# A change to a kernel

A Trainium2 kernel in Tile for eight cores. Each change is traced through the code before it is run; then its result is given, and at the end why.

## The kernel

This version passes the check below. Lines that stand in the diff are not repeated here, as marked.

~~~python
import concourse.bass as bass
from concourse import mybir
from concourse.libnrt import PhysicalAddress, get_dma_mask_from_physical, logical_to_physical_core_id
from concourse.masks import make_identity
BF = mybir.dt.bfloat16
F32 = mybir.dt.float32
OP = mybir.AluOpType
ACTF = mybir.ActivationFunctionType
AX = mybir.AxisListType.X
ENG = mybir.EngineType
NCH = 4
PIX = 16
C = 48
def input_shard_spec():
    return {"x": (("core_a", "core_b"), "hbm", None, None)}
def _phys(arm, r):
    base = arm.logical - arm.logical % 8
    return logical_to_physical_core_id(base + r, arm.node_id_4, trn_type="TRN2")
def fl(ap):
    return ap.rearrange("p a b -> p (a b)")
class K:
    pass
def prep_loads(tc, k, ins):
    nc = tc.nc
    p, g = k.const, nc.gpsimd
    k.wqkv_bf = p.tile([49, 144], BF, name="wqkv_bf")
    k.w1_bf = p.tile([49, 192], BF, name="w1_bf")
    k.gb = p.tile([49, 4], BF, name="gb")
    k.wp1 = p.tile([49, C], BF, name="wp1")
    k.b2t = p.tile([128, C], BF, name="b2t")
    k.w2a = p.tile([128, C], BF, name="w2a")
    k.w2r = p.tile([64, C], BF, name="w2r")
    k.brev = p.tile([64, 8, 45], BF, name="brev")
    q = nc.sync
    row = lambda ap: ap.unsqueeze(0)
    col = lambda ap: ap.unsqueeze(1)
    x = ins["x"]
    xv = x.rearrange("b h (s w) c -> s (b h) (w c)", s=2)
    n0 = PIX * C
    q.dma_start(out=k.xs[:, 0:PIX, :], in_=xv[:, :, 0:n0])
    a2 = nc.scalar
    a2.dma_start(out=k.wqkv_bf[0:48, :], in_=ins["L0_conv_qkv_w"][:, :])
    q.dma_start(out=k.gb[0:48, 0:1], in_=col(ins["L0_conv_norm1_g"][:]))
    a2.dma_start(out=k.gb[0:48, 1:2], in_=col(ins["L0_conv_norm1_b"][:]))
    q.dma_start(out=k.wqkv_bf[48:49, :], in_=row(ins["L0_conv_qkv_b"][:]))
    tab = ins["L0_conv_rel_bias_table"][:, :]
    w = 7 * 45 + 24
    src = bass.AP(tab.tensor, tab.offset, [[3, 8], [45, 8], [1, w]])
    q.dma_start(out=k.brev[:].rearrange("p a b -> p (a b)")[:, 0:w], in_=src)
    q.dma_start(out=k.xs[:, PIX:2 * PIX, :], in_=xv[:, :, n0:2 * n0])
    q.dma_start(out=k.xs[:, 2 * PIX:, :], in_=xv[:, :, 2 * n0:])
    q.dma_start(out=k.gb[0:48, 2:3], in_=col(ins["L0_conv_norm2_g"][:]))
    q.dma_start(out=k.gb[0:48, 3:4], in_=col(ins["L0_conv_norm2_b"][:]))
    q.dma_start(out=k.wp1[0:48, :], in_=ins["L0_conv_proj_w"][:, :])
    q.dma_start(out=k.wp1[48:49, :], in_=row(ins["L0_conv_proj_b"][:]))
    q.dma_start(out=k.b2t[:], in_=row(ins["L0_conv_fc2_b"][:]).broadcast_to([128, C]))
    q.dma_start(out=k.w1_bf[0:48, :], in_=ins["L0_conv_fc1_w"][:, :])
# ... lines 58 to 64 stand in the diff
    g.memset(k.cm[:], -1.0 / C)
    g.affine_select(out=k.cm[:], in_=k.cm[:], compare_op=OP.not_equal, fill=1.0 - 1.0 / C, base=0, pattern=[[-1, 64]], channel_multiplier=1)
    k.G = p.tile([49, 2, 2, 64], F32, name="G")
    g.memset(k.G[:], 0.0)
# ... lines 69 to 76 stand in the diff
    g.affine_select(out=jj[:], in_=jj[:], compare_op=OP.not_equal, fill=1.0, base=-63, pattern=[[0, 2], [1, 64]], channel_multiplier=1)
    k.AB = p.tile([128, 3, 2, 64], BF, name="AB")
# ... lines 79 to 152 stand in the diff
    px = slice(PIX * c0, PIX * c1)
    s1, ss = k.s1[:, px], k.ss[:, px]
    mu2 = w.tile([128, n], F32, name="mu2")
    v.tensor_scalar(out=s1, in0=s1, scalar1=1.0 / C, scalar2=None, op0=OP.mult)
# ... lines 157 to 204 stand in the diff
                t.matmul(S[64 * s:64 * s + 64, par, 0:384], lhsT=k.idb[r, r],
                         rhs=k.bias[r].rearrange("p h n -> p (h n)").unsqueeze(1).broadcast_to([64, 2, 192]), start=True, stop=False)
        for wi in range(2):
            for s in range(2):
                for par in range(2):
                    r = slice(64 * par, 64 * par + 64)
# ... lines 211 to 220 stand in the diff
                    for wp in range(2):
                        for s in range(2):
# ... lines 223 to 316 stand in the diff
    of = out.rearrange("b (q h) w c -> (b q) h w c", q=2)
    for arm in tc.SwitchCoreId([ENG.Pool, ENG.SP], n=256):
        rank = arm.logical % 8
        dst = _phys(arm, 0)
        pa = PhysicalAddress.from_phys(dst)
        if rank != 0:
            mask = get_dma_mask_from_physical(arm.pa.phys, dst)
            cc.remote_dma(out_ap=k.every[:, rank - 1, px, :].rearrange("p a b -> p (a b)"), in_ap=k.res[:, px, :].rearrange("p a b -> p (a b)"),
                          remote_sem=cc.sems[c], pid=pa.pnc, routing_id=pa.rid, dma_engine_mask=mask)
        else:
            if c == 0:
                cc.wait_entry_barrier(synchronizes=[k.every[:]])
            tot = sum(bin(get_dma_mask_from_physical(_phys(arm, s), dst)).count("1") for s in range(1, 8))
            cc.wait_inc(cc.sems[c], tot, acquire=[k.every[:, :, px, :]])
            nc.sync.dma_start(out=out.rearrange("b (q h) (s w) c -> (b q) s h (w c)", q=2, s=2)[0][:, :, PIX * c * C:(PIX * c + PIX) * C],
                              in_=k.res[:, px, :])
            for sd in range(2):
                nc.sync.dma_start(out=of[1:8, :, 64 * sd + PIX * c:64 * sd + PIX * c + PIX, :].rearrange("r h w c -> h r (w c)"),
                                  in_=k.every[64 * sd:64 * sd + 64, :, px, :].rearrange("p r w c -> p r (w c)"))
# ... lines 336 to 343 stand in the diff
        k.xn = p.tile([128, NCH, 8, 2, 64], BF, name="xn")
        k.res = p.tile([128, 64, C], BF, name="res")
        k.every = p.tile([128, 7, 64, C], BF, name="every")
        k.rl = p.tile([128, NCH, 2, 8, 3], F32, name="rl")
        k.s1 = p.tile([128, 64], F32, name="s1")
# ... lines 349 to 444 stand in the diff
~~~

## The check

Each version is built for the chip and then run in the instruction-level simulator with its race detector on. The run must end, and the outputs must be finite and agree with the reference within bounds. A version can fail by a data race, a semaphore race, a deadlock, NaN or inf, wrong values, a read of memory that it has not written, or a refusal by the build. The simulator fills memory that was never written with NaN and refuses most reads of bytes that still belong to an earlier tile. Tile gives a tile its slot at its first write; tiles of one tag take their slots in the order in which the code first writes them, while other ready work may be reordered; a deadlock over slots is found when the kernel is built.

## Change 1, to the kernel above

~~~diff
--- before.py
+++ after.py
@@ -58,7 +58,7 @@
     q.dma_start(out=k.w1_bf[48:49, :], in_=row(ins["L0_conv_fc1_b"][:]))
     q.dma_start(out=k.w2a[:, :], in_=ins["L0_conv_fc2_w"][0:128, :])
     q.dma_start(out=k.w2r[:, :], in_=ins["L0_conv_fc2_w"][128:192, :])
-def prep_compute(tc, k):
+def setup(tc, k):
     nc = tc.nc
     p, v, g, t, a = k.const, nc.vector, nc.gpsimd, nc.tensor, nc.scalar
     k.cm = p.tile([64, 64], F32, name="cm")
@@ -69,8 +69,6 @@
     g.memset(k.G[32:49, :, :, 48:49], 1.0)
     k.idb = p.tile([128, 128], BF, name="idb")
     make_identity(nc, k.idb[:])
-    k.mhalf = p.tile([128, 8], F32, name="mhalf")
-    g.memset(k.mhalf[:], -0.5)
     g.memset(k.xn[:].rearrange("p c j a e -> p (c j a) e")[:, :, 48:64], 1.0)
     jj = p.tile([64, 2, 64], BF, name="jj")
     g.memset(jj[:], 0.0)
@@ -79,74 +77,96 @@
     g.memset(k.AB[:], 0.0)
     k.wvb = p.tile([128, 2, C], BF, name="wvb")
     g.memset(k.wvb[:], 0.0)
-    for i in range(2):
+    for i in range(3):
         g.memset(k.vt[i][:, :, :, 16:17], 1.0)
         g.memset(k.ot[i][:, :, :, :, 48:64], 1.0)
         g.memset(k.x2n[i][:, :, :, 48:64], 1.0)
-    wqkv = p.tile([49, 144], F32, name="wqkv")
-    a.copy(out=wqkv[:], in_=k.wqkv_bf[:])
-    scale_rows(tc, k, 0)
-    ps = k.psm.tile([128, 512], F32, name="pm")
-    t.matmul(ps[:, 0:C], lhsT=fl(k.G[:, 0, :, :]), rhs=wqkv[:, 96:144], start=True, stop=True)
-    ps2 = k.pss.tile([128, 2, 512], F32, name="S")
-    for i in range(6):
-        t.matmul(ps2[0:16, i // 3, 128 * (i % 3):128 * (i % 3) + 128], lhsT=wqkv[:, 16 * i:16 * i + 16], rhs=fl(k.G[:, 0, :, :]), start=True, stop=True)
-    wT = p.tile([16, 2, 3, 2, 64], F32, name="wT")
-    a.copy(out=wT[:].rearrange("p a b c d -> p a (b c d)"), in_=ps2[0:16, :, 0:384])
-    for h in range(2):
-        a.copy(out=k.wvb[64 * h:64 * h + 64, h, :], in_=ps[64 * h:64 * h + 64, 0:C])
-    ps3 = k.psm.tile([128, 512], F32, name="pm")
-    for h in range(3):
-        t.matmul(ps3[:, 64 * h:64 * h + 64], lhsT=fl(wT[:, 0, h, :, :]), rhs=wT[:, 1, h, 0, :], start=True, stop=True)
-    for h in range(2):
-        a.activation(out=k.AB[64 * h:64 * h + 64, :, h, :], in_=ps3[64 * h:64 * h + 64, 0:192].rearrange("p (h c) -> p h c", h=3),
-                     func=ACTF.Copy, scale=0.25)
-    pb = k.psm.tile([128, 512], F32, name="pm")
-    t.matmul(pb[:, 0:192].rearrange("p (i e) -> p i e", i=8), lhsT=fl(jj[:]), rhs=k.brev[:, :, 0:24], start=True, stop=True)
-    a.copy(out=k.bias[:].rearrange("p h (i j) -> p i j h", i=8), in_=pb[:, 0:192].rearrange("p (i j h) -> p i j h", i=8, j=8))
+    k.jj = jj
+    for n, shape in (("w1q", [128, 2, 128]), ("w1b", [128, 2, 64]), ("wpx", [128, 2, C + 1]), ("w2b", [128, 2, C])):
+        setattr(k, n, p.tile(shape, BF, name=n))
+        g.memset(getattr(k, n)[:], 0.0)
+class Prep:
+    def __init__(self, tc, k):
+        self.tc, self.k, self.nc = tc, k, tc.nc
+        p = k.const
+        self.wqkv = p.tile([49, 144], F32, name="wqkv")
+        self.wq = p.tile([16, 3, 64], F32, name="wq")
+        self.wk = p.tile([16, 3, 64], F32, name="wk")
+        self.w1 = p.tile([49, 192], F32, name="w1")
+    def pG(self, e):
+        scale_rows(self.tc, self.k, 0)
+    def pw(self, e):
+        self.nc.scalar.copy(out=self.wqkv[:], in_=self.k.wqkv_bf[:])
+    def pm1(self, e):
+        k, t = self.k, self.nc.tensor
+        self.ps = k.psm.tile([128, 512], F32, name="pm")
+        t.matmul(self.ps[:, 0:C], lhsT=fl(k.G[:, 0, :, :]), rhs=self.wqkv[:, 96:144], start=True, stop=True)
+        self.ps2 = k.pss.tile([128, 2, 512], F32, name="S")
+        for i in range(6):
+            t.matmul(self.ps2[0:16, i // 3, 64 * (i % 3):64 * (i % 3) + 64], lhsT=self.wqkv[:, 16 * i:16 * i + 16], rhs=k.G[:, 0, 0, :],
+                     start=True, stop=True)
+    def pq(self, e):
+        self.nc.scalar.copy(out=self.wq[:].rearrange("p a b -> p (a b)"), in_=self.ps2[0:16, 0, 0:192])
+    def pk(self, e):
+        self.nc.vector.tensor_copy(out=self.wk[:].rearrange("p a b -> p (a b)"), in_=self.ps2[0:16, 1, 0:192])
+    def pm2(self, e):
+        self.ps3 = self.k.psm.tile([128, 512], F32, name="pm")
+        for i in range(2):
+            for h in range(3):
+                self.nc.tensor.matmul(self.ps3[64 * i:64 * i + 64, 64 * h:64 * h + 64], lhsT=self.wq[:, h, :], rhs=self.wk[:, h, :], start=True, stop=True)
+    def pa0(self, e):
+        self.nc.scalar.activation(out=self.k.AB[0:64, :, 0, :], in_=self.ps3[0:64, 0:192].rearrange("p (h c) -> p h c", h=3), func=ACTF.Copy, scale=0.25)
+    def pa1(self, e):
+        self.nc.vector.tensor_scalar(out=self.k.AB[64:128, :, 1, :], in0=self.ps3[64:128, 0:192].rearrange("p (h c) -> p h c", h=3), scalar1=0.25,
+                                     scalar2=None, op0=OP.mult)
+    def pv(self, e):
+        for h in range(2):
+            self.nc.scalar.copy(out=self.k.wvb[64 * h:64 * h + 64, h, :], in_=self.ps[64 * h:64 * h + 64, 0:C])
+    def pm3(self, e):
+        k = self.k
+        self.pb_ = k.psm.tile([128, 512], F32, name="pm")
+        self.nc.tensor.matmul(self.pb_[:, 0:192].rearrange("p (i e) -> p i e", i=8), lhsT=fl(k.jj[:]), rhs=k.brev[:, :, 0:24], start=True, stop=True)
+    def pb(self, e):
+        self.nc.scalar.copy(out=self.k.bias[:].rearrange("p h (i j) -> p i j h", i=8),
+                            in_=self.pb_[:, 0:192].rearrange("p (i j h) -> p i j h", i=8, j=8))
+    def pm4a(self, e):
+        k, v = self.k, self.nc.vector
+        scale_rows(self.tc, k, 1)
+        v.tensor_copy(out=self.w1[:], in_=k.w1_bf[:])
+        rs = k.const.tile([49, 1], F32, name="rs")
+        v.tensor_reduce(out=rs[:], in_=k.wp1[:], op=OP.add, axis=AX)
+        for h in range(2):
+            r = slice(64 * h, 64 * h + 49)
+            v.tensor_copy(out=k.wpx[r, h, 0:C], in_=k.wp1[:])
+            v.tensor_scalar(out=k.wpx[r, h, C:C + 1], in0=rs[:], scalar1=1.0 / C, scalar2=None, op0=OP.mult)
+            v.tensor_copy(out=k.w2b[64 * h:64 * h + 64, h, :], in_=k.w2r[:])
+    def pm4(self, e):
+        k = self.k
+        self.ps4 = k.psm.tile([128, 512], F32, name="pm")
+        self.nc.tensor.matmul(self.ps4[:, 0:192], lhsT=fl(k.G[:, 1, :, :]), rhs=self.w1[:], start=True, stop=True)
+    def pm4b(self, e):
+        k, v = self.k, self.nc.vector
+        for h in range(2):
+            s = slice(64 * h, 64 * h + 64)
+            v.tensor_copy(out=k.w1q[s, h, :], in_=self.ps4[s, 0:128])
+            v.tensor_copy(out=k.w1b[s, h, :], in_=self.ps4[s, 128:192])
 def scale_rows(tc, k, n):
     v = tc.nc.vector
     gf = k.const.tile([48, 2], F32, name="gf%d" % n)
     v.tensor_copy(out=gf[:], in_=k.gb[0:48, 2 * n:2 * n + 2])
     v.tensor_scalar(out=k.G[0:48, n, :, 0:48], in0=k.cm[0:48, 0:48].unsqueeze(1).broadcast_to([48, 2, 48]), scalar1=gf[:, 0:1], scalar2=None, op0=OP.mult)
     v.tensor_copy(out=k.G[0:48, n, :, 48:49], in_=gf[:, 1:2].unsqueeze(1).broadcast_to([48, 2, 1]))
-def prep_mlp(tc, k):
-    nc = tc.nc
-    p, v, t, g = k.const, nc.vector, nc.tensor, nc.gpsimd
-    scale_rows(tc, k, 1)
-    w1 = p.tile([49, 192], F32, name="w1")
-    v.tensor_copy(out=w1[:], in_=k.w1_bf[:])
-    ps = k.psm.tile([128, 512], F32, name="pm")
-    t.matmul(ps[:, 0:192], lhsT=fl(k.G[:, 1, :, :]), rhs=w1[:], start=True, stop=True)
-    k.w1q = p.tile([128, 2, 128], BF, name="w1q")
-    k.w1b = p.tile([128, 2, 64], BF, name="w1b")
-    k.wpx = p.tile([128, 2, C + 1], BF, name="wpx")
-    k.w2b = p.tile([128, 2, C], BF, name="w2b")
-    for w in (k.w1q, k.w1b, k.wpx, k.w2b):
-        g.memset(w[:], 0.0)
-    rs = p.tile([49, 1], F32, name="rs")
-    v.tensor_reduce(out=rs[:], in_=k.wp1[:], op=OP.add, axis=AX)
-    for h in range(2):
-        s = slice(64 * h, 64 * h + 64)
-        v.tensor_copy(out=k.w1q[s, h, :], in_=ps[s, 0:128])
-        v.tensor_copy(out=k.w1b[s, h, :], in_=ps[s, 128:192])
-        r = slice(64 * h, 64 * h + 49)
-        v.tensor_copy(out=k.wpx[r, h, 0:C], in_=k.wp1[:])
-        v.tensor_scalar(out=k.wpx[r, h, C:C + 1], in0=rs[:], scalar1=1.0 / C, scalar2=None, op0=OP.mult)
-        v.tensor_copy(out=k.w2b[s, h, :], in_=k.w2r[:])
 def rsqrt(tc, out, x):
     a = tc.nc.scalar
     a.activation(out=x, in_=x, func=ACTF.Ln)
     a.activation(out=out, in_=x, func=ACTF.Exp, scale=-0.5)
 def ln1_stats(tc, k, c, sq_only=False):
-    v, a = tc.nc.vector, tc.nc.scalar
+    a = tc.nc.scalar
     cx = slice(PIX * c, PIX * c + PIX)
     if sq_only:
         k.sq[c] = k.sqp.tile([128, PIX, C], F32, name="sq")
         a.activation(out=k.sq[c][:], in_=k.xs[:, cx, :], func=ACTF.Square)
         return
-    v.tensor_reduce(out=k.s1[:, cx], in_=k.xs[:, cx, :], op=OP.add, axis=AX)
-    v.tensor_reduce(out=k.ss[:, cx], in_=k.sq[c][:], op=OP.add, axis=AX)
 def ln1_rstd(tc, k, c0, c1):
     v, w = tc.nc.vector, k.work
     n = (c1 - c0) * PIX
@@ -157,48 +177,54 @@
     v.tensor_tensor(out=mu2[:], in0=s1, in1=s1, op=OP.mult)
     v.tensor_scalar(out=ss, in0=ss, scalar1=1.0 / C, scalar2=1e-5, op0=OP.mult, op1=OP.add)
     v.tensor_tensor(out=ss, in0=ss, in1=mu2[:], op=OP.subtract)
-    rsqrt(tc, k.rstd[:, px], ss)
+def ln1_rsqrt(tc, k, c0, c1):
+    px = slice(PIX * c0, PIX * c1)
+    rsqrt(tc, k.rstd[:, px], k.ss[:, px])
 def ln1_scale(tc, k, c, eng):
     cx = slice(PIX * c, PIX * c + PIX)
     eng.tensor_tensor(out=k.xn[:, c].rearrange("p j a e -> p a j e")[:, :, :, 0:C],
                       in0=k.xs[:, cx, :].rearrange("p (a j) e -> p a j e", a=2),
                       in1=k.rstd[:, cx].rearrange("p (a j) -> p a j", a=2).unsqueeze(3).broadcast_to([128, 2, 8, C]), op=OP.mult)
+def evac(nc, e, out, in_):
+    if e == "ACT":
+        nc.scalar.copy(out=out, in_=in_)
+    else:
+        nc.vector.tensor_copy(out=out, in_=in_)
 class Chunk:
     def __init__(self, tc, k, c):
         self.tc, self.k, self.c, self.nc = tc, k, c, tc.nc
-    def T(self):
-        k, t, v = self.k, self.nc.tensor, self.nc.vector
-        pT = k.pst.tile([128, 8, 128], BF, name="pb")
+        self.vt, self.o, self.x2n = k.vt[c % 3], k.ot[c % 3], k.x2n[c % 3]
+        self.py, self.pv, self.Sp, self.Xs, self.Hp, self.Zp, self.sq = {}, {}, {}, {}, {}, {}, {}
+    def get(self, name, shape, dt=BF):
+        if not hasattr(self, name):
+            setattr(self, name, self.k.work.tile(shape, dt, name=name))
+        return getattr(self, name)
+    def T(self, e):
+        k, t = self.k, self.nc.tensor
+        self.pT = k.pst.tile([128, 8, 128], BF, name="pb")
         for j in range(8):
-            t.transpose(pT[:, j, :], fl(k.xn[:, self.c, j]), k.idb[:])
-        xT = k.work.tile([128, 8, 2, 8, 8], BF, name="xT")
-        pTv = pT[:].rearrange("p j (s w i) -> p s w j i", s=2, w=8)
-        for sd in range(2):
-            v.tensor_copy(out=xT[:, :, sd], in_=pTv[:, sd])
+            t.transpose(self.pT[:, j, :], fl(k.xn[:, self.c, j]), k.idb[:])
+    def xT(self, e, sd):
+        xT = self.get("xTt", [128, 8, 2, 8, 8])
+        evac(self.nc, e, xT[:, :, sd], self.pT[:].rearrange("p j (s w i) -> p s w j i", s=2, w=8)[:, sd])
         self.xTw = xT[:].rearrange("p w s j i -> p w (s j i)")
-        self.y = k.work.tile([128, 3, 8, 2, 64], BF, name="y")
-        self.PT = k.work.tile([128, 2, 8, 3, 64], BF, name="PT")
-        self.vt, self.o, self.x2n = k.vt[self.c % 2], k.ot[self.c % 2], k.x2n[self.c % 2]
-    def Y(self, hf, onact):
-        k, t, v, a = self.k, self.nc.tensor, self.nc.vector, self.nc.scalar
-        ws = slice(4 * hf, 4 * hf + 4)
-        for h in range(3):
-            py = k.psm.tile([128, 512], F32, name="pm")
-            t.matmul(py[:], lhsT=fl(k.AB[:, h, :, :]), rhs=self.xTw[:, ws, :], start=True, stop=True)
-            o = self.y[:, h, ws].rearrange("p a b c -> p (a b c)")
-            if onact[h]:
-                a.copy(out=o, in_=py[:])
-            else:
-                v.tensor_copy(out=o, in_=py[:])
-    def V(self, hf):
-        k, t, v = self.k, self.nc.tensor, self.nc.vector
-        pv = k.psm.tile([128, 512], F32, name="pm")
+    def Y(self, e, hf, h):
+        k = self.k
+        self.py[hf, h] = k.psm.tile([128, 512], F32, name="pm")
+        self.nc.tensor.matmul(self.py[hf, h][:], lhsT=fl(k.AB[:, h, :, :]), rhs=self.xTw[:, 4 * hf:4 * hf + 4, :], start=True, stop=True)
+    def ye(self, e, hf, h):
+        y = self.get("y", [128, 3, 8, 2, 64])
+        evac(self.nc, e, y[:, h, 4 * hf:4 * hf + 4].rearrange("p a b c -> p (a b c)"), self.py[hf, h][:])
+    def V(self, e, hf):
+        k = self.k
+        self.pv[hf] = k.psm.tile([128, 512], F32, name="pm")
         for w4 in range(4):
-            t.matmul(pv[:, 96 * w4:96 * w4 + 96], lhsT=self.xTw[:, 4 * hf + w4, :], rhs=k.wvb[:], start=True, stop=True)
-        v.tensor_copy(out=self.vt[:, 8 * hf:8 * hf + 8, :, 0:16], in_=pv[:, 0:384].rearrange("p (a h d) -> p a h d", a=8, h=3))
-    def S(self, gr):
-        k, t, a = self.k, self.nc.tensor, self.nc.scalar
-        S = k.pss.tile([128, 2, 512], F32, name="S")
+            self.nc.tensor.matmul(self.pv[hf][:, 96 * w4:96 * w4 + 96], lhsT=self.xTw[:, 4 * hf + w4, :], rhs=k.wvb[:], start=True, stop=True)
+    def ve(self, e, hf):
+        evac(self.nc, e, self.vt[:, 8 * hf:8 * hf + 8, :, 0:16], self.pv[hf][:, 0:384].rearrange("p (a h d) -> p a h d", a=8, h=3))
+    def S(self, e, gr):
+        k, t = self.k, self.nc.tensor
+        S = self.Sp[gr] = k.pss.tile([128, 2, 512], F32, name="S")
         for par in range(2):
             r = slice(64 * par, 64 * par + 64)
             for s in range(2):
@@ -211,10 +237,12 @@
                     wr = 2 * gr + wi
                     t.matmul(S[64 * s:64 * s + 64, par, 192 * wi:192 * wi + 192], lhsT=self.xTw[r, wr, 64 * s:64 * s + 64],
                              rhs=self.y[r, :, wr, s, :].rearrange("p h (j i) -> p h i j", j=8), start=False, stop=(wi == 1))
-        a.activation(out=self.PT[:, :, 2 * gr:2 * gr + 2].rearrange("p a w h n -> p a (w h n)"), in_=S[:, :, 0:384], func=ACTF.Exp)
-    def AV(self):
-        k, t, v = self.k, self.nc.tensor, self.nc.vector
-        Os = [k.psm.tile([128, 512], F32, name="pm") for s in range(2)]
+    def ex(self, e, gr):
+        PT = self.get("PT", [128, 2, 8, 3, 64])
+        self.nc.scalar.activation(out=PT[:, :, 2 * gr:2 * gr + 2].rearrange("p a w h n -> p a (w h n)"), in_=self.Sp[gr][:, :, 0:384], func=ACTF.Exp)
+    def AV(self, e):
+        k, t = self.k, self.nc.tensor
+        self.Os = [k.psm.tile([128, 512], F32, name="pm") for s in range(2)]
         for w4 in range(4):
             for par in range(2):
                 for h in range(3):
@@ -223,94 +251,114 @@
                             r = slice(64 * s, 64 * s + 64)
                             wr = 2 * w4 + wp
                             b = (w4 * 2 + par) * 51 + h * 17
-                            t.matmul(Os[s][64 * wp:64 * wp + 64, b:b + 17], lhsT=self.PT[r, par, wr, h, :], rhs=self.vt[r, 2 * wr + par, h, :],
+                            t.matmul(self.Os[s][64 * wp:64 * wp + 64, b:b + 17], lhsT=self.PT[r, par, wr, h, :], rhs=self.vt[r, 2 * wr + par, h, :],
                                      start=True, stop=True)
-        for s in range(2):
-            Ov = Os[s][:, 0:408].rearrange("p (a h d) -> p a h d", a=8, h=3)
-            rl = k.rl[:, self.c, s]
-            v.reciprocal(out=rl, in_=Ov[:, :, :, 16])
-            v.tensor_tensor(out=self.o[:, s].rearrange("p a b e -> p (a b) e")[:, :, 0:48].rearrange("p a (h d) -> p a h d", h=3),
-                            in0=Ov[:, :, :, 0:16], in1=rl.unsqueeze(3).broadcast_to([128, 8, 3, 16]), op=OP.mult)
-    def OT(self):
-        k, t, v = self.k, self.nc.tensor, self.nc.vector
-        pO = k.pst.tile([128, 8, 128], BF, name="pb")
+    def rc(self, e, s):
+        self.nc.vector.reciprocal(out=self.k.rl[:, self.c, s], in_=self.Os[s][:, 0:408].rearrange("p (a h d) -> p a h d", a=8, h=3)[:, :, :, 16])
+    def nm(self, e, s):
+        self.nc.vector.tensor_tensor(out=self.o[:, s].rearrange("p a b e -> p (a b) e")[:, :, 0:48].rearrange("p a (h d) -> p a h d", h=3),
+                                     in0=self.Os[s][:, 0:408].rearrange("p (a h d) -> p a h d", a=8, h=3)[:, :, :, 0:16],
+                                     in1=self.k.rl[:, self.c, s].unsqueeze(3).broadcast_to([128, 8, 3, 16]), op=OP.mult)
+    def OT(self, e):
+        k, t = self.k, self.nc.tensor
+        self.pO = k.pst.tile([128, 8, 128], BF, name="pb")
         for s in range(2):
             for w4 in range(4):
-                t.transpose(pO[:, 4 * s + w4, :], fl(self.o[:, s, w4]), k.idb[:])
-        OT = k.work.tile([128, 8, 128], BF, name="OT")
-        v.tensor_copy(out=OT[:], in_=pO[:])
-        self.OTv = fl(OT[:]).rearrange("p (t j) -> p j t", j=8)
-        self.ss = k.work.tile([128, 2, 2, 4], F32, name="ss2")
-        self.mu = k.work.tile([128, 2, 2, 4], F32, name="mu")
-        self.rstd = k.work.tile([128, 2, 2, 4], F32, name="rstd2")
-        self.x1 = k.work.tile([128, 2, 2, 4, C], F32, name="x1")
-    def X(self, jh):
-        k, t, v, a, c = self.k, self.nc.tensor, self.nc.vector, self.nc.scalar, self.c
+                t.transpose(self.pO[:, 4 * s + w4, :], fl(self.o[:, s, w4]), k.idb[:])
+    def oe(self, e):
+        o = self.get("OTt", [128, 8, 128])
+        evac(self.nc, e, o[:], self.pO[:])
+        self.OTv = fl(o[:]).rearrange("p (t j) -> p j t", j=8)
+    def X(self, e, jh):
+        k = self.k
+        X = k.psm.tile([128, 512], F32, name="pm")
+        Xf = self.Xs[jh] = X[:, 0:392].rearrange("p (a b e) -> p a b e", a=2, b=4)
+        for j in range(4):
+            self.nc.tensor.matmul(Xf[:, :, j, :], lhsT=self.OTv[:, 4 * jh + j], rhs=k.wpx[:], start=True, stop=True)
+    def x1(self, e, jh):
+        k, v, c = self.k, self.nc.vector, self.c
         js = slice(4 * jh, 4 * jh + 4)
-        X = k.psm.tile([128, 512], F32, name="pm")
-        Xf = X[:, 0:392].rearrange("p (a b e) -> p a b e", a=2, b=4)
-        for j in range(4):
-            t.matmul(Xf[:, :, j, :], lhsT=self.OTv[:, 4 * jh + j], rhs=k.wpx[:], start=True, stop=True)
+        x1, mu = self.get("x1t", [128, 2, 2, 4, C], F32), self.get("mu", [128, 2, 2, 4], F32)
         xsv = k.xs[:].rearrange("p (w j) e -> p w j e", j=8)
         s1v = k.s1[:].rearrange("p (w j) -> p w j", j=8)
-        v.tensor_tensor(out=self.x1[:, jh], in0=Xf[:, :, :, 0:C], in1=xsv[:, 2 * c:2 * c + 2, js, :], op=OP.add)
-        v.tensor_tensor(out=self.mu[:, jh], in0=Xf[:, :, :, C], in1=s1v[:, 2 * c:2 * c + 2, js], op=OP.add)
-        self.sq = getattr(self, "sq", {})
-        self.sq[jh] = k.work.tile([128, 2, 4, C], F32, name="sq2")
-    def SQ(self, jh):
-        k, v, a = self.k, self.nc.vector, self.nc.scalar
-        a.activation(out=self.sq[jh][:], in_=self.x1[:, jh], func=ACTF.Square)
-        v.tensor_reduce(out=self.ss[:, jh], in_=self.sq[jh][:], op=OP.add, axis=AX)
-    def R(self, onact):
-        k, v, g = self.k, self.nc.vector, self.nc.gpsimd
+        Xf = self.Xs[jh]
+        v.tensor_tensor(out=x1[:, jh], in0=Xf[:, :, :, 0:C], in1=xsv[:, 2 * c:2 * c + 2, js, :], op=OP.add)
+        v.tensor_tensor(out=mu[:, jh], in0=Xf[:, :, :, C], in1=s1v[:, 2 * c:2 * c + 2, js], op=OP.add)
+    def sq2(self, e, jh):
+        self.sq[jh] = self.k.work.tile([128, 2, 4, C], F32, name="sq2")
+        if e == "ACT":
+            self.nc.scalar.activation(out=self.sq[jh][:], in_=self.x1t[:, jh], func=ACTF.Square)
+        else:
+            self.nc.gpsimd.tensor_tensor(out=self.sq[jh][:], in0=self.x1t[:, jh], in1=self.x1t[:, jh], op=OP.mult)
+    def rd(self, e, jh):
+        self.nc.vector.tensor_reduce(out=self.get("ss", [128, 2, 2, 4], F32)[:, jh], in_=self.sq[jh][:], op=OP.add, axis=AX)
+    def flat(self):
         f = lambda x: x[:].rearrange("p a b c -> p (a b c)")
-        v.tensor_scalar(out=f(self.ss), in0=f(self.ss), scalar1=1.0 / C, scalar2=1e-5, op0=OP.mult, op1=OP.add)
-        v.tensor_tensor(out=f(self.mu), in0=f(self.mu), in1=f(self.mu), op=OP.mult)
-        v.tensor_tensor(out=f(self.ss), in0=f(self.ss), in1=f(self.mu), op=OP.subtract)
-        if onact:
-            rsqrt(self.tc, f(self.rstd), f(self.ss))
+        return f(self.ss), f(self.mu), f(self.get("rstd", [128, 2, 2, 4], F32))
+    def Rd(self, e):
+        v = self.nc.vector
+        ss, mu, y = self.flat()
+        v.tensor_tensor(out=mu, in0=mu, in1=mu, op=OP.mult)
+        v.tensor_scalar(out=ss, in0=ss, scalar1=1.0 / C, scalar2=1e-5, op0=OP.mult, op1=OP.add)
+        v.tensor_tensor(out=ss, in0=ss, in1=mu, op=OP.subtract)
+    def Ra(self, e):
+        ss, mu, y = self.flat()
+        if e == "ACT":
+            rsqrt(self.tc, y, ss)
+            return
+        v = self.nc.vector
+        self.Rd(e)
+        I32 = mybir.dt.int32
+        v.tensor_scalar(out=y.bitcast(I32), in0=ss.bitcast(I32), scalar1=1, scalar2=None, op0=OP.logical_shift_right)
+        v.tensor_scalar(out=y.bitcast(I32), in0=y.bitcast(I32), scalar1=-1, scalar2=0x5F3759DF, op0=OP.mult, op1=OP.add)
+        for _ in range(3):
+            v.scalar_tensor_tensor(out=mu, in0=y, scalar=-0.5, in1=y, op0=OP.mult, op1=OP.mult)
+            v.tensor_tensor(out=mu, in0=mu, in1=ss, op=OP.mult)
+            v.scalar_tensor_tensor(out=y, in0=mu, scalar=1.5, in1=y, op0=OP.add, op1=OP.mult)
+    def xn(self, e, jh):
+        js = slice(4 * jh, 4 * jh + 4)
+        (self.nc.vector if e == "DVE" else self.nc.gpsimd).tensor_tensor(
+            out=self.x2n[:, js, :, 0:C].rearrange("p j a e -> p a j e"), in0=self.x1t[:, jh],
+            in1=self.rstd[:, jh].unsqueeze(3).broadcast_to([128, 2, 4, C]), op=OP.mult)
+    def b2(self, e):
+        x1f = self.x1t[:].rearrange("p a b c e -> p (a b c) e")
+        self.nc.gpsimd.tensor_tensor(out=x1f, in0=x1f, in1=self.k.b2t[:].unsqueeze(1).broadcast_to([128, PIX, C]), op=OP.add)
+    def N(self, e, jh):
+        k = self.k
+        if jh == 0:
+            self.pN = k.pst.tile([128, 8, 128], BF, name="pb")
+        for j in range(4 * jh, 4 * jh + 4):
+            self.nc.tensor.transpose(self.pN[:, j, :], fl(self.x2n[:, j]), k.idb[:])
+    def ne(self, e, jh):
+        js = slice(4 * jh, 4 * jh + 4)
+        evac(self.nc, e, self.get("x2T", [128, 8, 128])[:, js, :], self.pN[:, js, :])
+    def H1(self, e, jh):
+        k = self.k
+        H = self.Hp[jh] = k.pss.tile([128, 2, 512], F32, name="S")
+        for q in range(2):
+            self.nc.tensor.matmul(H[:, q, :], lhsT=k.w1q[:, q, :], rhs=self.x2T[:, 4 * jh:4 * jh + 4, :], start=True, stop=True)
+    def g1(self, e, jh):
+        self.nc.scalar.activation(out=self.get("G1", [128, 2, 2, 512])[:, jh], in_=self.Hp[jh][:], func=ACTF.Gelu)
+    def H2(self, e):
+        k = self.k
+        H = self.Hp[2] = k.pss.tile([128, 2, 512], F32, name="S")
         for jh in range(2):
-            if not onact:
-                g.tensor_tensor(out=f(self.rstd)[:, 8 * jh:8 * jh + 8], in0=f(self.ss)[:, 8 * jh:8 * jh + 8], in1=k.mhalf[:], op=OP.pow)
-            js = slice(4 * jh, 4 * jh + 4)
-            g.tensor_tensor(out=self.x2n[:, js, :, 0:C].rearrange("p j a e -> p a j e"), in0=self.x1[:, jh],
-                            in1=self.rstd[:, jh].unsqueeze(3).broadcast_to([128, 2, 4, C]), op=OP.mult)
-        x1f = self.x1[:].rearrange("p a b c e -> p (a b c) e")
-        g.tensor_tensor(out=x1f, in0=x1f, in1=k.b2t[:].unsqueeze(1).broadcast_to([128, PIX, C]), op=OP.add)
-    def N(self):
-        k, v, t = self.k, self.nc.vector, self.nc.tensor
-        pT = k.pst.tile([128, 8, 128], BF, name="pb")
-        self.x2T = k.work.tile([128, 8, 128], BF, name="x2T")
-        for j in range(8):
-            t.transpose(pT[:, j, :], fl(self.x2n[:, j]), k.idb[:])
-        v.tensor_copy(out=self.x2T[:], in_=pT[:])
-        self.G1 = k.work.tile([128, 2, 2, 512], BF, name="G1")
-        self.G2 = k.work.tile([128, 2, 512], BF, name="G2")
-    def H1(self, jh):
-        k, t, a = self.k, self.nc.tensor, self.nc.scalar
-        js = slice(4 * jh, 4 * jh + 4)
-        H = k.pss.tile([128, 2, 512], F32, name="S")
-        for q in range(2):
-            t.matmul(H[:, q, :], lhsT=k.w1q[:, q, :], rhs=self.x2T[:, js, :], start=True, stop=True)
-        a.activation(out=self.G1[:, jh], in_=H[:], func=ACTF.Gelu)
-    def H2(self):
-        k, t, a = self.k, self.nc.tensor, self.nc.scalar
-        H = k.pss.tile([128, 2, 512], F32, name="S")
-        for jh in range(2):
-            t.matmul(H[:, jh, :], lhsT=fl(k.w1b[:]), rhs=self.x2T[:, 4 * jh:4 * jh + 4, :], start=True, stop=True)
-        a.activation(out=self.G2[:], in_=H[:], func=ACTF.Gelu)
-    def Z(self, jh):
-        k, t, v, c = self.k, self.nc.tensor, self.nc.vector, self.c
-        rsv = k.res[:].rearrange("p (w j) e -> p w j e", j=8)
-        js = slice(4 * jh, 4 * jh + 4)
+            self.nc.tensor.matmul(H[:, jh, :], lhsT=fl(k.w1b[:]), rhs=self.x2T[:, 4 * jh:4 * jh + 4, :], start=True, stop=True)
+    def g2(self, e):
+        self.nc.scalar.activation(out=self.get("G2", [128, 2, 512])[:], in_=self.Hp[2][:], func=ACTF.Gelu)
+    def Z(self, e, jh):
+        k, t = self.k, self.nc.tensor
         Y = k.psm.tile([128, 512], F32, name="pm")
-        Yf = Y[:, 0:384].rearrange("p (a b e) -> p a b e", a=2, b=4)
+        Yf = self.Zp[jh] = Y[:, 0:384].rearrange("p (a b e) -> p a b e", a=2, b=4)
         for j in range(4):
             ts = slice(128 * j, 128 * j + 128)
             t.matmul(Yf[:, :, j, :], lhsT=self.G2[:, jh, ts], rhs=k.w2b[:], start=(j == 0), stop=False)
             for q in range(2):
                 t.matmul(Yf[:, q, j, :], lhsT=self.G1[:, jh, q, ts], rhs=k.w2a[:], start=False, stop=(j == 3 and q == 1))
-        v.tensor_tensor(out=rsv[:, 2 * c:2 * c + 2, js, :], in0=Yf, in1=self.x1[:, jh], op=OP.add)
+    def re(self, e, jh):
+        c = self.c
+        rsv = self.k.res[:].rearrange("p (w j) e -> p w j e", j=8)
+        self.nc.vector.tensor_tensor(out=rsv[:, 2 * c:2 * c + 2, 4 * jh:4 * jh + 4, :], in0=self.Zp[jh], in1=self.x1t[:, jh], op=OP.add)
 def ship(tc, k, cc, c, out):
     nc = tc.nc
     px = slice(PIX * c, PIX * c + PIX)
@@ -336,8 +384,8 @@
 def kernel(tc, ins, outs):
     nc = tc.nc
     k = K()
-    with tc.sbuf_pool(name="const", bufs=1) as k.const, tc.sbuf_pool(name="work", bufs=2) as k.work, \
-            tc.sbuf_pool(name="sqp", bufs=4) as k.sqp, \
+    with tc.sbuf_pool(name="const", bufs=1) as k.const, tc.sbuf_pool(name="work", bufs=3) as k.work, \
+            tc.sbuf_pool(name="sqp", bufs=2) as k.sqp, \
             tc.psum_pool(name="pss", bufs=2) as k.pss, tc.psum_pool(name="psm", bufs=3) as k.psm, tc.psum_pool(name="pst", bufs=1) as k.pst:
         p = k.const
         k.xs = p.tile([128, 64, C], BF, name="xs")
@@ -349,96 +397,84 @@
         k.ss = p.tile([128, 64], F32, name="ss")
         k.rstd = p.tile([128, 64], F32, name="rstd")
         k.bias = p.tile([128, 3, 64], BF, name="bias")
-        k.vt = [p.tile([128, 16, 3, 17], BF, name="vt%d" % i) for i in range(2)]
-        k.ot = [p.tile([128, 2, 4, 2, 64], BF, name="ot%d" % i) for i in range(2)]
-        k.x2n = [p.tile([128, 8, 2, 64], BF, name="x2n%d" % i) for i in range(2)]
+        k.vt = [p.tile([128, 16, 3, 17], BF, name="vt%d" % i) for i in range(3)]
+        k.ot = [p.tile([128, 2, 4, 2, 64], BF, name="ot%d" % i) for i in range(3)]
+        k.x2n = [p.tile([128, 8, 2, 64], BF, name="x2n%d" % i) for i in range(3)]
         prep_loads(tc, k, ins)
         with tc.collective(replica_groups=[list(range(8))], shared_outs=[k.every[:]], sems=NCH) as cc:
             k.sq = {}
+            setup(tc, k)
             ch = [Chunk(tc, k, c) for c in range(NCH)]
             with tc.manual_schedule(engines={ENG.PE, ENG.DVE, ENG.Activation}):
                 body(tc, k, cc, ch, outs[0])
+ORDER = """
+s1_0:DVE sq0:ACT pG:DVE pw:ACT ss_0:DVE pm1:PE sq1:ACT pm3:PE rs0d:DVE sq2:ACT pk:DVE ss_1:DVE rs0a:ACT pb:ACT pv:ACT pq:ACT sc0:DVE sq3:ACT
+pm2:PE s1_1:DVE T.0:PE pa0:ACT pa1:DVE xT0.0:ACT pm4a:DVE xT1.0:ACT Y01.0:PE ss_3:DVE Y00.0:PE ye01.0:ACT Y10.0:PE ss_2:DVE ye00.0:ACT
+V1.0:PE ye10.0:ACT Y12.0:PE rs1d:DVE ve1.0:ACT Y02.0:PE ye12.0:DVE rs1a:ACT pm4:PE ye02.0:ACT s1_3:DVE sc1:POOL Y11.0:PE S1.0:PE ye11.0:ACT
+pm4b:DVE S0.0:PE ex1.0:ACT V0.0:PE T.1:PE ve0.0:ACT S2.0:PE s1_2:DVE xT0.1:ACT ex2.0:ACT xT1.1:DVE rs2d:DVE V0.1:PE ex0.0:ACT V1.1:PE
+Y10.1:PE ve0.1:DVE S3.0:PE rs2a:ACT ye10.1:DVE ve1.1:ACT Y02.1:PE sc3:POOL ex3.0:ACT Y01.1:PE ye02.1:DVE Y12.1:PE ye01.1:ACT ye12.1:DVE
+Y11.1:PE sc2:POOL Y00.1:PE ye11.1:ACT T.3:PE ye00.1:DVE AV.0:PE xT0.3:ACT xT1.3:ACT S3.1:PE rc1.0:DVE V0.3:PE rc0.0:DVE ex3.1:ACT nm1.0:DVE
+T.2:PE nm0.0:DVE Y01.3:PE ve0.3:ACT S0.1:PE xT0.2:DVE ye01.3:ACT xT1.2:DVE Y11.3:PE ex0.1:ACT Y02.3:PE ye11.3:DVE Y12.2:PE ye02.3:ACT
+OT.0:PE ye12.2:DVE Y10.2:PE oe.0:ACT Y00.2:PE ye10.2:DVE Y02.2:PE S2.1:PE ye02.2:DVE ye00.2:ACT X1.0:PE ex2.1:ACT S1.1:PE x11.0:DVE X0.0:PE
+ex1.1:ACT Y12.3:PE sq21.0:POOL x10.0:DVE V0.2:PE ye12.3:ACT ve0.2:DVE sq20.0:POOL V1.2:PE Y00.3:PE rd1.0:DVE ve1.2:ACT Y11.2:PE ye00.3:ACT
+rd0.0:DVE V1.3:PE ye11.2:ACT ve1.3:DVE Y01.2:PE Rd.0:DVE S2.2:PE ye01.2:ACT AV.1:PE Ra.0:ACT ex2.2:ACT xn1.0:DVE xn0.0:POOL S0.2:PE
+rc0.1:DVE S3.2:PE rc1.1:DVE b2.0:POOL ex0.2:ACT nm0.1:DVE N0.0:PE nm1.1:DVE N1.0:PE ex3.2:ACT S1.2:PE ne0.0:DVE Y10.3:PE ne1.0:DVE ex1.2:ACT
+H10.0:PE ye10.3:DVE OT.1:PE g10.0:ACT AV.2:PE oe.1:DVE H11.0:PE rc0.2:DVE rc1.2:DVE nm0.2:DVE X1.1:PE g11.0:ACT H2.0:PE nm1.2:DVE x11.1:DVE
+X0.1:PE OT.2:PE g2.0:ACT x10.1:DVE sq21.1:POOL S3.3:PE oe.2:DVE sq20.1:ACT S0.3:PE ex3.3:ACT Z0.0:PE rd1.1:DVE rd0.1:DVE X0.2:PE Z1.0:PE
+re0.0:DVE re1.0:DVE X1.2:PE Rd.1:DVE ex0.3:ACT S1.3:PE x11.2:DVE Ra.1:ACT S2.3:PE x10.2:DVE sq21.2:POOL ex1.3:ACT xn0.1:DVE ex2.3:ACT
+sq20.2:POOL rd1.2:DVE N0.1:PE xn1.1:DVE AV.3:PE ne0.1:ACT rd0.2:DVE b2.1:POOL Rd.2:DVE N1.1:PE rc0.3:DVE H10.1:PE Ra.2:ACT rc1.3:DVE
+nm0.3:DVE ne1.1:ACT xn0.2:POOL nm1.3:DVE g10.1:ACT H2.1:PE xn1.2:DVE OT.3:PE b2.2:POOL oe.3:DVE X1.3:PE g2.1:ACT X0.3:PE x11.3:DVE N0.2:PE
+H11.1:PE x10.3:DVE ne0.2:ACT sq21.3:POOL N1.2:PE Z0.1:PE g11.1:ACT ne1.2:DVE sq20.3:POOL H10.2:PE rd1.3:DVE re0.1:DVE Z1.1:PE g10.2:ACT
+H11.2:PE rd0.3:DVE re1.1:DVE g11.2:ACT H2.2:PE Ra.3:DVE g2.2:ACT xn0.3:DVE xn1.3:POOL Z1.2:PE N0.3:PE b2.3:POOL re1.2:DVE N1.3:PE ne0.3:ACT
+Z0.2:PE ne1.3:ACT H10.3:PE re0.2:DVE H11.3:PE g10.3:ACT g11.3:ACT H2.3:PE g2.3:ACT Z1.3:PE Z0.3:PE re1.3:DVE re0.3:DVE
+""".split()
 def body(tc, k, cc, ch, out):
     nc = tc.nc
-    lnx = lambda: nc.scalar.preload_act_table_set("natural_log_exp_and_others")
-    A, D = (1, 1, 1), (0, 0, 0)
+    eng = {"DVE": nc.vector, "POOL": nc.gpsimd}
+    nc.scalar.preload_act_table_set("natural_log_exp_and_others")
     wz = k.const.tile([128, 512], BF, name="wz")
-    nc.gpsimd.memset(wz[:], 0.0)
+    nc.vector.memset(wz[:], 0.0)
     pz = k.psm.tile([128, 512], F32, name="pm")
     for i in range(16):
         nc.tensor.matmul(pz[:], lhsT=wz[:, 0:128], rhs=wz[:], start=True, stop=True)
-    lnx()
-    ln1_stats(tc, k, 0, True)
-    ln1_stats(tc, k, 0)
-    ln1_rstd(tc, k, 0, 1)
-    ln1_stats(tc, k, 1, True)
-    ln1_scale(tc, k, 0, nc.vector)
-    prep_compute(tc, k)
-    ln1_stats(tc, k, 1)
-    ln1_rstd(tc, k, 1, 2)
-    ln1_scale(tc, k, 1, nc.gpsimd)
-    ln1_stats(tc, k, 2, True)
-    ln1_stats(tc, k, 3, True)
-    for p in range(2):
-        a, b = ch[2 * p], ch[2 * p + 1]
-        if p == 0:
-            a.T()
-            a.Y(0, A)
-            a.V(0)
-        a.S(0)
-        a.S(1)
-        a.Y(1, A if p == 0 else (1, 0, 1))
-        a.V(1)
-        if p == 0:
-            ln1_stats(tc, k, 2)
-            ln1_stats(tc, k, 3)
-            ln1_rstd(tc, k, 2, 4)
-            for c in (2, 3):
-                ln1_scale(tc, k, c, nc.gpsimd)
-        b.T()
-        a.S(2)
-        a.S(3)
-        b.Y(0, (1, 0, 1))
-        b.V(0)
-        b.S(0)
-        a.AV()
-        b.S(1)
-        b.Y(1, (1, 0, 1))
-        b.V(1)
-        if p == 0:
-            prep_mlp(tc, k)
-        a.OT()
-        b.S(2)
-        b.S(3)
-        a.X(0)
-        a.SQ(0)
-        a.X(1)
-        a.SQ(1)
-        a.R(True)
-        b.AV()
-        a.N()
-        b.OT()
-        a.H1(0)
-        a.H2()
-        b.X(0)
-        b.X(1)
-        b.SQ(0)
-        b.SQ(1)
-        b.R(False)
-        a.H1(1)
-        a.Z(0)
-        a.Z(1)
-        ship(tc, k, cc, a.c, out)
-        if p == 0:
-            ch[2].T()
-            ch[2].Y(0, D)
-            ch[2].V(0)
-        b.N()
-        b.H1(0)
-        b.H2()
-        b.H1(1)
-        if p == 0:
-            lnx()
-        b.Z(0)
-        b.Z(1)
-        ship(tc, k, cc, b.c, out)
+    prep = Prep(tc, k)
+    left = {c: 2 for c in range(NCH)}
+    table = "E"
+    for item in ORDER:
+        name, e = item.split(":")
+        if "." in name:
+            st, c = name.split(".")
+            c = int(c)
+            need = {"ex": "E", "Ra": "E", "g1": "G", "g2": "G"}.get(st[:2]) if e == "ACT" else None
+            if need and need != table:
+                table = need
+                if need == "E":
+                    nc.scalar.preload_act_table_set("natural_log_exp_and_others")
+            o = ch[c]
+            if hasattr(o, st):
+                getattr(o, st)(e)
+            elif st[:1] == "Y":
+                o.Y(e, int(st[1]), int(st[2]))
+            elif st[:2] == "ye":
+                o.ye(e, int(st[2]), int(st[3]))
+            else:
+                getattr(o, st[:-1])(e, int(st[-1]))
+            if st[:2] == "re":
+                left[c] -= 1
+                if left[c] == 0:
+                    ship(tc, k, cc, c, out)
+        elif name[:2] == "sq":
+            ln1_stats(tc, k, int(name[2]), True)
+        elif name[:3] == "s1_":
+            cx = slice(PIX * int(name[3]), PIX * int(name[3]) + PIX)
+            nc.vector.tensor_reduce(out=k.s1[:, cx], in_=k.xs[:, cx, :], op=OP.add, axis=AX)
+        elif name[:3] == "ss_":
+            c = int(name[3])
+            nc.vector.tensor_reduce(out=k.ss[:, PIX * c:PIX * c + PIX], in_=k.sq[c][:], op=OP.add, axis=AX)
+        elif name[:2] == "rs":
+            i = int(name[2])
+            (ln1_rstd if name[3] == "d" else ln1_rsqrt)(tc, k, i, 4 if i == 2 else i + 1)
+        elif name[:2] == "sc":
+            ln1_scale(tc, k, int(name[2]), eng[e])
+        else:
+            getattr(prep, name)(e)
~~~

### Trace

1. The hunks, in order.
   - `prep_compute` becomes `setup`: Pool memsets only; `mhalf` goes; three `vt`/`ot`/`x2n`; zeroed `w1q`, `w1b`, `wpx`, `w2b`.
   - `Prep` splits the weight folding; `wT` becomes `wq`, `wk`; `ps3` is written in two 64-partition halves.
   - `ln1_stats` keeps the square; `ln1_rsqrt` is split off.
   - `Chunk` is cut into single-engine stages over tags `pm`, `S`, `pb` and lazily made work tiles; `Ra` gains a DVE form.
   - `work` goes to 3 buffers and `sqp` to 2.
   - `ORDER` and `body` dispatch the stages; `wz` is zeroed on DVE.

2. Does dispatch reach the right method? `hasattr(o, st)` is tried first. `T`, `AV`, `OT`, `oe`, `Rd`, `Ra`, `b2`, `H2`, `g2` are methods. `sq20` is no attribute, so `sq2(e, 0)`; `x11` gives `x1(e, 1)`; `H10` gives `H1(e, 0)`. The lazy names `xTt`, `OTt`, `x1t`, `G1`, `ss`, `rstd` shadow no method. In `Prep`, tile `pb_` leaves method `pb` intact, and `Chunk.pv` is another class. Dispatch holds.

3. Does the new folding compute the same product? `ps2[0:16, i // 3, 64*(i%3)...]` puts q heads in bank 0 and k heads in bank 1, columns 0 to 191. `pq` and `pk` read exactly those 192. `ps3[64*i:64*i+64, 64*h:...]` is `wq`ᵀ·`wk` for both halves; each matmul is its own `start=True` group, so cleared bits lose no sum. `pa0` takes rows 0–63 and `pa1` rows 64–127, both times 0.25. `G` column 48 of row 48 is the Pool memset, the rest `scale_rows`. The values match the old form.

4. Can `sqp` with 2 slots block? `sq2` needs `ss_0`; DVE reaches it after `s1_0`, `pG`. `sq3` needs `ss_1`, which follows `pk`, which needs `pm1`, which needs `pw`; ACT issues `pw` before `sq1`. No cycle.

5. Does the `pm` tag, 3 slots, stall against itself? First trips: `pz`, `ps`, `pb_`, then `pm2` takes `pz`'s slot. Chunk 0: Y01, Y00, ye01, Y10, ye00, V1, ye10: two live. `pm4`, Y11, ye11, `pm4b`, V0.0: fine. Middle: `AV.0` takes two, `V0.3` the third; `Y01.3` is the next and `nm1.0`, `nm0.0` are listed before it, so either pair slot is free. `AV.2` two, `X1.1` third; `X0.1` comes after `nm0.2`, `nm1.2` and `x11.1`. `Z0.0`, `X0.2`, `Z1.0` make three, then `re0.0` precedes `X1.2`. Last: `Z1.3`, `Z0.3` are two. Every allocation has its slot released earlier in the list, so the list itself is an executable order.

6. The same for `S` (2 slots of 2 banks) and `pb` (1). S1.0, S0.0, ex1.0, S2.0, ex2.0, ex0.0, S3.0. Then S0.2, S3.2, ex0.2, ex3.2, S1.2. S3.3, S0.3, ex3.3, ex0.3, S1.3, S2.3. H stages each follow a release. For `pb`: T.0 until xT1.0; T.1, T.3, T.2; OT.0/oe.0; N0.0–ne1.0; OT.1/oe.1; OT.2/oe.2; N0.1–ne1.1; OT.3/oe.3; N0.2–ne1.2; N0.3. None overlap. Banks: 3 + 4 + 1 = 8, as before.

7. Does a consumer precede its producer in `ORDER`? S for gr 0, 1 needs ye00, 01, 02, gr 2, 3 needs ye10, 11, 12. S1.0 follows ye02.0; S2.0 follows ye11.0; S0.1 and S1.1 follow ye00.1; S2.2 follows ye11.2; S0.2 follows ye01.2; S3.3 follows ye10.3. AV for each chunk follows four ex and two ve. `rs2d` follows s1_2, s1_3, ss_2, ss_3; sc3 and sc2 follow `rs2a`. `Z0.1` follows g10.1 and g2.1; `Z1.1` follows g11.1. H10.1 reads only half 0 of `x2T`, written by ne0.1. All six Y per chunk occur.

8. Chunk 3 shares `vt[0]`, `ot[0]`, `x2n[0]` with chunk 0. Is an old value overwritten early? `ve0.3` is after `AV.0`; `nm0.3` is after `OT.0`; `xn0.3` is after `N1.0`. Tile orders writes behind those reads. The ones columns are set for `range(3)`.

9. Work tags with 3 slots, four chunks: the fourth `xTt` (chunk 2) needs S3.0; the fourth `x1t` (x11.3) needs re1.0, listed earlier; `sq2` has eight tiles, and sq20.2 needs rd1.1, sq21.3 needs rd0.1, both earlier. `x1t` is squared and normalised before `b2` adds to it, and `re` follows `b2`. Work holds about 29 KiB per set, 88 KiB over three; with some 90 KiB of constants and 6 KiB of `sqp` it stays well below 208 KiB.

10. `Ra.3:DVE` is the only use of the integer seed. There is no `Rd.3`, and `Ra` calls `Rd` itself, so `ss` is variance plus 1e-5 once. The shift is exact on raw bits. Is `* -1 + 0x5F3759DF` harmful, since the Trainium skill's VectorE page states integer arithmetic is exact only below 2^24? Rounding near 2^29–2^31 costs at most some 128 units of the mantissa's 2^23, a relative 1e-5 in the seed. Three passes of `y*(1.5 - 0.5*x*y*y)` take the seed's 3 % to fp32 rounding. The `mu` scratch was consumed by `Rd`. Values close; acceptance of the int32 view rests on the builder, with nothing printed against it.

11. Operand legality: Pool's `sq2`, `xn`, `b2` touch SBUF only; PSUM is read by ACT and DVE; the DVE ops on PSUM take one PSUM input. ACT table needs: `ex` and `Ra` on ACT reload the exp/ln set after Gelu, and `Ra.3` avoids a switch.

12. `ship` runs when both `re` of a chunk are issued, in order 0, 1, 2, 3, so `c == 0` still carries the entry barrier first. Semaphores are one per chunk, unchanged.

13. Forecast: no fault is found. The riskiest new access is chunk 3's write into `vt[0]`, closed by `AV.0` standing before `ve0.3`; the int32 seed leaves the main remaining doubt. A pass is expected.

Verdict before the run: it passes the check (chance of passing: 86 in 100).

### Result

The version passed the check.

## Why change 1 passed

A near version deadlocked:

~~~text
concourse.bass_interp.DeadlockException: Deadlock detected!
Tile x1t_1145 (needed by I-1147, InstTensorTensor from kernel.py::285) is waiting for a slot of tag 'x1t' (without tag= or offset=, a tile's tag is its name) of pool 'work' (bufs=2); all of that tag's slots are held by x1t_756, x1t_808.
If the tiles on a line above must be live at the same time, raise bufs= for their tag or give some of them another tag.
Core 0, ins I-1148, InstTensorTensor from kernel.py::286 deadlocked waiting for instruction I-1147, InstTensorTensor from kernel.py::285 to start in instruction I-1148
[cut]
~~~

From that version to this one (the hunks that bear on the fault; 3 others are left out):

~~~diff
--- before.py
+++ after.py
@@ -385,6 +385,6 @@
     nc = tc.nc
     k = K()
-    with tc.sbuf_pool(name="const", bufs=1) as k.const, tc.sbuf_pool(name="work", bufs=2) as k.work, \
-            tc.sbuf_pool(name="sqp", bufs=4) as k.sqp, \
+    with tc.sbuf_pool(name="const", bufs=1) as k.const, tc.sbuf_pool(name="work", bufs=3) as k.work, \
+            tc.sbuf_pool(name="sqp", bufs=2) as k.sqp, \
             tc.psum_pool(name="pss", bufs=2) as k.pss, tc.psum_pool(name="psm", bufs=3) as k.psm, tc.psum_pool(name="pst", bufs=1) as k.pst:
         p = k.const
@@ -409,23 +409,23 @@
                 body(tc, k, cc, ch, outs[0])
 ORDER = """
-s1_0:DVE sq0:ACT pG:DVE pw:ACT ss_0:DVE pm1:PE sq1:ACT pm3:PE rs0d:DVE pq:ACT pb:ACT ss_1:DVE rs0a:ACT sq3:ACT sc0:DVE pv:ACT sq2:ACT pk:DVE
-T.0:PE s1_1:DVE pm2:PE xT0.0:ACT rs1d:DVE xT1.0:ACT pa1:DVE rs1a:ACT ss_3:DVE V0.0:PE pa0:ACT sc1:POOL ve0.0:ACT Y00.0:PE pm4a:DVE Y11.0:PE
-ye00.0:ACT Y10.0:PE ye11.0:ACT ss_2:DVE Y12.0:PE ye10.0:ACT T.1:PE ye12.0:DVE Y01.0:PE xT0.1:DVE Y02.0:PE xT1.1:DVE ye01.0:ACT S3.0:PE
-ye02.0:DVE Y00.1:PE ex3.0:ACT Y12.1:PE s1_3:DVE S1.0:PE ye12.1:ACT Y02.1:PE ye00.1:DVE S2.0:PE ex1.0:ACT Y10.1:PE ye02.1:DVE Y01.1:PE
-ex2.0:ACT S0.0:PE ye10.1:DVE Y11.1:PE ye01.1:ACT s1_2:DVE V0.1:PE ye11.1:ACT S1.1:PE ve0.1:ACT V1.1:PE rs2d:DVE ex0.0:ACT V1.0:PE pm4:PE
-ve1.1:DVE ve1.0:ACT S0.1:PE pm4b:DVE rs2a:ACT AV.0:PE ex1.1:ACT sc2:POOL ex0.1:ACT S2.1:PE rc0.0:DVE nm0.0:DVE ex2.1:ACT S3.1:PE sc3:POOL
-rc1.0:DVE T.2:PE nm1.0:DVE ex3.1:ACT xT0.2:DVE AV.1:PE xT1.2:DVE OT.0:PE rc0.1:DVE rc1.1:DVE Y01.2:PE nm1.1:DVE oe.0:ACT nm0.1:DVE Y02.2:PE
-ye01.2:DVE ye02.2:ACT X1.0:PE OT.1:PE x11.0:DVE X0.0:PE oe.1:ACT Y00.2:PE sq21.0:POOL x10.0:DVE Y10.2:PE ye00.2:DVE sq20.0:POOL Y11.2:PE
-ye10.2:ACT T.3:PE rd1.0:DVE ye11.2:ACT X0.1:PE rd0.0:DVE xT0.3:ACT Y12.2:PE V1.2:PE x10.1:DVE S0.2:PE ye12.2:ACT xT1.3:DVE S3.2:PE
-sq20.1:ACT Rd.0:DVE Y01.3:PE ve1.2:ACT rd0.1:DVE Y11.3:PE ex3.2:ACT V1.3:PE ye01.3:DVE ve1.3:ACT S2.2:PE ye11.3:DVE Ra.0:ACT Y12.3:PE
-ex0.2:ACT xn0.0:DVE xn1.0:POOL Y10.3:PE Y02.3:PE ye12.3:DVE ye10.3:ACT N0.0:PE b2.0:POOL N1.0:PE ye02.3:DVE ex2.2:ACT Y00.3:PE X1.1:PE
-ye00.3:DVE S1.2:PE ne0.0:ACT V0.2:PE x11.1:DVE ex1.2:ACT V0.3:PE H10.0:PE ve0.2:DVE sq21.1:POOL ve0.3:ACT ne1.0:DVE AV.2:PE g10.0:ACT
-rd1.1:DVE Rd.1:DVE H11.0:PE rc1.2:DVE rc0.2:DVE nm1.2:DVE g11.0:ACT nm0.2:DVE H2.0:PE OT.2:PE g2.0:ACT S0.3:PE oe.2:DVE Ra.1:ACT S3.3:PE
-Z1.0:PE X1.2:PE re1.0:DVE X0.2:PE ex0.3:ACT xn0.1:DVE xn1.1:POOL Z0.0:PE x10.2:DVE ex3.3:ACT N0.1:PE b2.1:POOL N1.1:PE x11.2:DVE S1.3:PE
-sq20.2:ACT ne0.1:DVE sq21.2:ACT S2.3:PE ne1.1:DVE ex1.3:ACT rd1.2:DVE rd0.2:DVE ex2.3:ACT H2.1:PE Rd.2:DVE AV.3:PE re0.0:DVE Ra.2:ACT
-g2.1:ACT xn0.2:DVE xn1.2:POOL H11.1:PE rc1.3:DVE nm1.3:DVE b2.2:POOL N0.2:PE N1.2:PE rc0.3:DVE ne0.2:DVE nm0.3:DVE g11.1:ACT H10.1:PE
-ne1.2:DVE OT.3:PE g10.1:ACT Z1.1:PE oe.3:DVE H2.2:PE re1.1:DVE X1.3:PE g2.2:ACT X0.3:PE x11.3:DVE H10.2:PE Z0.1:PE x10.3:DVE sq21.3:POOL
-g10.2:ACT H11.2:PE re0.1:DVE sq20.3:POOL rd1.3:DVE g11.2:ACT Z0.2:PE rd0.3:DVE Z1.2:PE Ra.3:DVE xn0.3:DVE xn1.3:POOL re1.2:DVE N0.3:PE
-b2.3:POOL N1.3:PE ne0.3:DVE re0.2:DVE H10.3:PE ne1.3:ACT H2.3:PE g10.3:ACT g2.3:ACT H11.3:PE Z0.3:PE g11.3:ACT re0.3:DVE Z1.3:PE re1.3:DVE
+s1_0:DVE sq0:ACT pG:DVE pw:ACT ss_0:DVE pm1:PE sq1:ACT pm3:PE rs0d:DVE sq2:ACT pk:DVE ss_1:DVE rs0a:ACT pb:ACT pv:ACT pq:ACT sc0:DVE sq3:ACT
+pm2:PE s1_1:DVE T.0:PE pa0:ACT pa1:DVE xT0.0:ACT pm4a:DVE xT1.0:ACT Y01.0:PE ss_3:DVE Y00.0:PE ye01.0:ACT Y10.0:PE ss_2:DVE ye00.0:ACT
+V1.0:PE ye10.0:ACT Y12.0:PE rs1d:DVE ve1.0:ACT Y02.0:PE ye12.0:DVE rs1a:ACT pm4:PE ye02.0:ACT s1_3:DVE sc1:POOL Y11.0:PE S1.0:PE ye11.0:ACT
+pm4b:DVE S0.0:PE ex1.0:ACT V0.0:PE T.1:PE ve0.0:ACT S2.0:PE s1_2:DVE xT0.1:ACT ex2.0:ACT xT1.1:DVE rs2d:DVE V0.1:PE ex0.0:ACT V1.1:PE
+Y10.1:PE ve0.1:DVE S3.0:PE rs2a:ACT ye10.1:DVE ve1.1:ACT Y02.1:PE sc3:POOL ex3.0:ACT Y01.1:PE ye02.1:DVE Y12.1:PE ye01.1:ACT ye12.1:DVE
+Y11.1:PE sc2:POOL Y00.1:PE ye11.1:ACT T.3:PE ye00.1:DVE AV.0:PE xT0.3:ACT xT1.3:ACT S3.1:PE rc1.0:DVE V0.3:PE rc0.0:DVE ex3.1:ACT nm1.0:DVE
+T.2:PE nm0.0:DVE Y01.3:PE ve0.3:ACT S0.1:PE xT0.2:DVE ye01.3:ACT xT1.2:DVE Y11.3:PE ex0.1:ACT Y02.3:PE ye11.3:DVE Y12.2:PE ye02.3:ACT
+OT.0:PE ye12.2:DVE Y10.2:PE oe.0:ACT Y00.2:PE ye10.2:DVE Y02.2:PE S2.1:PE ye02.2:DVE ye00.2:ACT X1.0:PE ex2.1:ACT S1.1:PE x11.0:DVE X0.0:PE
+ex1.1:ACT Y12.3:PE sq21.0:POOL x10.0:DVE V0.2:PE ye12.3:ACT ve0.2:DVE sq20.0:POOL V1.2:PE Y00.3:PE rd1.0:DVE ve1.2:ACT Y11.2:PE ye00.3:ACT
+rd0.0:DVE V1.3:PE ye11.2:ACT ve1.3:DVE Y01.2:PE Rd.0:DVE S2.2:PE ye01.2:ACT AV.1:PE Ra.0:ACT ex2.2:ACT xn1.0:DVE xn0.0:POOL S0.2:PE
+rc0.1:DVE S3.2:PE rc1.1:DVE b2.0:POOL ex0.2:ACT nm0.1:DVE N0.0:PE nm1.1:DVE N1.0:PE ex3.2:ACT S1.2:PE ne0.0:DVE Y10.3:PE ne1.0:DVE ex1.2:ACT
+H10.0:PE ye10.3:DVE OT.1:PE g10.0:ACT AV.2:PE oe.1:DVE H11.0:PE rc0.2:DVE rc1.2:DVE nm0.2:DVE X1.1:PE g11.0:ACT H2.0:PE nm1.2:DVE x11.1:DVE
+X0.1:PE OT.2:PE g2.0:ACT x10.1:DVE sq21.1:POOL S3.3:PE oe.2:DVE sq20.1:ACT S0.3:PE ex3.3:ACT Z0.0:PE rd1.1:DVE rd0.1:DVE X0.2:PE Z1.0:PE
+re0.0:DVE re1.0:DVE X1.2:PE Rd.1:DVE ex0.3:ACT S1.3:PE x11.2:DVE Ra.1:ACT S2.3:PE x10.2:DVE sq21.2:POOL ex1.3:ACT xn0.1:DVE ex2.3:ACT
+sq20.2:POOL rd1.2:DVE N0.1:PE xn1.1:DVE AV.3:PE ne0.1:ACT rd0.2:DVE b2.1:POOL Rd.2:DVE N1.1:PE rc0.3:DVE H10.1:PE Ra.2:ACT rc1.3:DVE
+nm0.3:DVE ne1.1:ACT xn0.2:POOL nm1.3:DVE g10.1:ACT H2.1:PE xn1.2:DVE OT.3:PE b2.2:POOL oe.3:DVE X1.3:PE g2.1:ACT X0.3:PE x11.3:DVE N0.2:PE
+H11.1:PE x10.3:DVE ne0.2:ACT sq21.3:POOL N1.2:PE Z0.1:PE g11.1:ACT ne1.2:DVE sq20.3:POOL H10.2:PE rd1.3:DVE re0.1:DVE Z1.1:PE g10.2:ACT
+H11.2:PE rd0.3:DVE re1.1:DVE g11.2:ACT H2.2:PE Ra.3:DVE g2.2:ACT xn0.3:DVE xn1.3:POOL Z1.2:PE N0.3:PE b2.3:POOL re1.2:DVE N1.3:PE ne0.3:ACT
+Z0.2:PE ne1.3:ACT H10.3:PE re0.2:DVE H11.3:PE g10.3:ACT g11.3:ACT H2.3:PE g2.3:ACT Z1.3:PE Z0.3:PE re1.3:DVE re0.3:DVE
 """.split()
 def body(tc, k, cc, ch, out):
~~~

The version could most easily have broken on tag `x1t`. Each chunk owns one tile, first written in `x1` and held until both its `re` stages have read it. PE, DVE and ACT run in `ORDER` under `manual_schedule`, so a write that waits for a slot also holds back the later DVE stages that would free it.

The near version shows this. With `work` at `bufs=2`, chunks 0 and 1 hold both slots. Its list has `x10.2:DVE` while `re0.0:DVE` stands later on DVE. The add waits for chunk 0's tile, and the stage that would release it is queued behind the add. The message fits: `x1t_1145` is the third tile, with `x1t_756` and `x1t_808` the holders. I-1147 is likely the first add of `x1` for chunk 2, and I-1148 the `mu` add behind it.

Here `re0.0:DVE re1.0:DVE` stand before `x11.2:DVE`, and `bufs=3` gives chunk 2 its own slot anyway. The third slot is still needed: `x11.3` precedes `re0.1` and `re1.1`, so two slots of `x1t` would block there (not run). With the whole pool at two, tag `xTt` would block earlier: `xT0.2` would wait for `S2.1` and `S1.1`, which stand on PE behind `Y12.2`, a reader of that tile. With three, it takes chunk 0's slot, already released.

The deciding rule, from the message and the check's text: a tile waits for a slot of its tag until an earlier tile is released.

On a chip. No chip run of this version is shown, and a pass in the simulator leaves that open.

The trace in hindsight. Step 9 decided it: the fourth `x1t` "needs re1.0, listed earlier", which is the near version's failing tag. Steps 5, 6 and 8 close the PSUM tags and the shared `vt`, `ot`, `x2n` in the same way. False: step 9, "88 KiB over three"; the printed work tiles sum to 29,504 bytes, 86.4 KiB over three before padding. False: step 1, "Pool memsets only"; `setup` also keeps `g.affine_select` and `make_identity`. False: step 3, "the rest `scale_rows`"; the other columns of `G`'s row 48 and its columns 49 to 63 keep the 0.0 of `g.memset(k.G[:], 0.0)`, which leaves the conclusion standing. Step 10 left the int32 view to the builder; the result settles that the build takes it and that the values agree in the simulator.

To carry over. When a change hand-orders stages over rotating tiles, list each tag's first writes and last readers, and check that with its `bufs=` every release stands earlier in the list than the write needing that slot, above all where both are on one engine.
